# A change to a kernel

A Trainium2 kernel in raw Bass. Each change is traced through the code before it is run; then its result is given, and at the end why.

## The inputs

From the reference program:

~~~python
kernel_name = 'mk_dlrm_tower_d1_rec_r8_a82cc0'
~~~

The reference program's inputs, by name, type and shape:

~~~text
r_dense_features: float32 [2048, 128]
ids: int32 [2048, 26]
tbl_0: float32 [1000, 128]
tbl_1: float32 [1000, 128]
tbl_2: float32 [12500, 128]
tbl_3: float32 [1250, 128]
tbl_4: float32 [125000, 128]
tbl_5: float32 [1250, 128]
tbl_6: float32 [1250, 128]
tbl_7: float32 [1000, 128]
tbl_8: float32 [12500, 128]
tbl_9: float32 [1000, 128]
tbl_10: float32 [12500, 128]
tbl_11: float32 [1000, 128]
tbl_12: float32 [12500, 128]
tbl_13: float32 [1000, 128]
tbl_14: float32 [1000, 128]
tbl_15: float32 [12500, 128]
tbl_16: float32 [1000, 128]
tbl_17: float32 [12500, 128]
tbl_18: float32 [1000, 128]
tbl_19: float32 [1000, 128]
tbl_20: float32 [12500, 128]
tbl_21: float32 [1250, 128]
tbl_22: float32 [12500, 128]
tbl_23: float32 [1000, 128]
tbl_24: float32 [1000, 128]
tbl_25: float32 [1000, 128]
W_top1: float32 [607, 512]
b_top1: float32 [512]
W_top2: float32 [512, 256]
b_top2: float32 [256]
W_top3: float32 [256, 1]
~~~

## The kernel

This version passes the check below.

~~~python
from contextlib import ExitStack
import concourse.bass as bass
from concourse import mybir
F32 = mybir.dt.float32
F32R = mybir.dt.float32r
I32 = mybir.dt.int32
U32 = mybir.dt.uint32
ALU = mybir.AluOpType
ACT = mybir.ActivationFunctionType
P = 128
BATCH = 2048
D = 128
NF = 26
GROUP = 256
NGROUP = BATCH // GROUP
TILES = GROUP // P
NJ, NP = 4, 64
NQ = NP // TILES
SLOTS = NF + 1
ROWS = NJ * SLOTS - 1
VOCAB = [1000, 1000, 12500, 1250, 125000, 1250, 1250, 1000, 12500, 1000, 12500, 1000, 12500,
         1000, 1000, 12500, 1000, 12500, 1000, 1000, 12500, 1250, 12500, 1000, 1000, 1000]
NX = 7
SMALL = 1000
VC = 8
VP = SMALL // VC
PICKED = [f for f in range(NF) if VOCAB[f] == SMALL][:NX]
GATHERED = [f for f in range(NF) if f not in PICKED]
NG = len(GATHERED)
ORDER = GATHERED + PICKED
MAIN = [range(0, 12, 2), range(1, 12, 2)]
REST = [range(12, NF, 2), range(13, NF, 2)]
def runs(slots):
    return sum(NF - s for s in slots)
NMAIN, NREST = [runs(m) for m in MAIN], [runs(r) for r in REST]
CHUNK = [NMAIN[0], NMAIN[1], NP + NREST[1]]
ZCOLS = NMAIN[0] + CHUNK[2]
REST_ROWS = [(0, NP), (NP, CHUNK[2])]
OFF = [runs(MAIN[s % 2][:s // 2]) if s in MAIN[s % 2] else
       NMAIN[0] + NP * (s % 2) + runs(range(REST[s % 2][0], s, 2)) for s in range(NF)]
H1, H2 = 512, 256
M1, M2 = H1 // P, H2 // P
RING = 3
STAGE = 3
HALF = (NX + 1) // 2
TRUNS = [(s, min(4, NG + 1 - s)) for s in range(0, NG + 1, 4)]
TUNITS = [(t, s, n) for t in range(TILES) for s, n in TRUNS]
GUNITS = NP // 4
GTUNITS = [list(range(s, min(s + 8, NF), 2)) for s in range(0, NF, 8)]
PICK_UNITS = [list(range(k, min(k + 2, NX))) for k in range(0, NX, 2)]
FILL = {"G": [0], "L1X": [], "GT": [1, 2], "ZT": [3, 4], "L1": [5], "L2": [6]}
NT = len(TRUNS)
T_FILL = {"L1": range(NT // 2), "L2": range(NT // 2, NT)}
PROLOGUE_T = [range(0), range(0), range(0, 2), range(2, 3), range(3, 4), range(4, NT), range(0)]
LATE = 5
MIDDLE = 2
E0, E1, G0, G1, T0, T1, H0, H1B = range(8)
BANK = {("PICK", u): (E0, E1)[u % 2] for u in range(len(PICK_UNITS))}
BANK |= {("T", u): (T0, T1, G0, G1)[u % 4] for u in range(NT)}
BANK |= {("G", u): (T0, T1, G0, G1)[u % 4] for u in range(GUNITS)}
BANK |= {("T", u): (E0, E1, H0, H1B)[(u - NT) % 4] for u in range(NT, 2 * NT)}
BANK |= {("GT", u): (T0, T1, G0, G1)[u % 4] for u in range(len(GTUNITS))}
BANK |= {("ZT", 0): T0, ("ZT", 1): T1, ("L1", 0): H0, ("L1", 1): H1B, ("L2", 0): H0, ("L2", 1): H1B, ("L3", 0): H0}
USES = list(BANK)
AHEAD = (GUNITS // TILES - 2, GUNITS // TILES - 2)
BEFORE = {use: sum(BANK[o] == BANK[use] for o in USES[:n]) for n, use in enumerate(USES)}
PER_GROUP = [sum(BANK[o] == b for o in USES) for b in range(8)]
FULL_BEFORE = {use: sum(BANK[o] == BANK[use] and o[0] != "PICK" for o in USES[:n]) for n, use in enumerate(USES)}
FULL_PER_GROUP = [sum(BANK[o] == b and o[0] != "PICK" for o in USES) for b in range(8)]
def gram_steps(units):
    steps = []
    for u in units:
        steps += [(v, j) for v, j in ((u, 3), (u - 1, 1), (u, 2), (u - 1, 0)) if v in units]
    return steps + [(units[-1], 1), (units[-1], 0)]
GRAM_STEPS = [gram_steps(range(n)) + gram_steps(range(n, GUNITS)) for n in AHEAD]
def build(nc, dense, idx, rows, gathered_tables, picked_tables, w1p, w1a, w1b, b1, w2, b2, w3,
          ident_in, vid_in, y):
    with ExitStack() as ctx:
        def sb(name, shape, dt=F32):
            return ctx.enter_context(nc.sbuf_tensor(name, shape, dt))
        def sem(name):
            return ctx.enter_context(nc.semaphore(name))
        idx_sb = [sb(f"idx{h}", [P, TILES, NG], U32) for h in (0, 1)]
        dense_sb = [sb(f"dense{h}", [P, TILES, D]) for h in (0, 1)]
        rows_sb = [sb(f"rows{q}", [P, HALF, GROUP], I32) for q in (0, 1)]
        E = sb("E", [P, 2 * TILES, NG, D])
        ET = sb("ET", [P, NP, NJ, SLOTS])
        shared = sb("shared", [P, max(STAGE * VC * D, NF * NP + NJ * ZCOLS)])
        raw = shared[:, 0:STAGE * VC * D].rearrange("p (n m) -> p n m", n=STAGE)
        G = shared[0:ROWS, 0:NF * NP].rearrange("q (f p) -> q f p", p=NP)
        Z = shared[:, NF * NP:NF * NP + NJ * ZCOLS].rearrange("p (j m) -> p j m", j=NJ)
        y_row = sb("y_row", [1, 2, GROUP])
        table_hi = sb("table_hi", [P, NX, VC * D], F32R)
        table_lo = sb("table_lo", [P, NX, VC * D], F32R)
        onehot = sb("onehot", [P, RING, VC, GROUP], F32R)
        zT_hi = sb("zT_hi", [P, len(CHUNK), GROUP], F32R)
        zT_lo = sb("zT_lo", [P, len(CHUNK), GROUP], F32R)
        xT_hi = sb("xT_hi", [P, GROUP], F32R)
        xT_lo = sb("xT_lo", [P, GROUP], F32R)
        h1T = sb("h1T", [P, M1, GROUP])
        h2T = sb("h2T", [P, M2, GROUP])
        ones = sb("ones", [P, 1])
        ident = sb("ident", [P, P])
        vid = sb("vid", [P, VC])
        w1p_hi = sb("w1p_hi", [P, len(CHUNK), H1], F32R)
        w1p_lo = sb("w1p_lo", [P, len(CHUNK), H1], F32R)
        w1d_hi = sb("w1d_hi", [P, H1], F32R)
        w1d_lo = sb("w1d_lo", [P, H1], F32R)
        w1_raw = E[:, 2 * TILES - 1, :, :].rearrange("p a b -> p (a b)")
        w1p_raw = w1_raw[:, 0:len(CHUNK) * H1].rearrange("p (c m) -> p c m", c=len(CHUNK))
        w1a_raw = w1_raw[:, 3 * H1:4 * H1]
        w1b_raw = h1T[:, 0:2, :].rearrange("p a b -> p (a b)")
        w2_sb = sb("w2_sb", [P, M1, H2])
        w3_sb = sb("w3_sb", [P, M2])
        b1_sb = sb("b1_sb", [P, M1])
        b2_sb = sb("b2_sb", [P, M2])
        bank = [ctx.enter_context(nc.psum_tensor(f"bank_{n}", [P, 512], F32))
                for n in ("E0", "E1", "G0", "G1", "T0", "T1", "H0", "H1")]
        consts_loaded = sem("consts_loaded")
        weights_loaded = sem("weights_loaded")
        w1_loaded = sem("w1_loaded")
        idx_loaded = [sem(f"idx_loaded{h}") for h in (0, 1)]
        dense_loaded = [sem(f"dense_loaded{h}") for h in (0, 1)]
        rows_loaded = [sem(f"rows_loaded{q}") for q in (0, 1)]
        raw_loaded = [sem(f"raw_loaded{n}") for n in range(STAGE)]
        gathered = [[sem(f"gathered{n}_{k}") for k in range(len(TRUNS))] for n in range(2 * TILES)]
        hi_ready = sem("hi_ready")
        lo_ready = sem("lo_ready")
        w1d_sum = sem("w1d_sum")
        w1_hi_ready = sem("w1_hi_ready")
        w1_ready = sem("w1_ready")
        z_hi_ready = sem("z_hi_ready")
        x_lo_ready = sem("x_lo_ready")
        onehot_ready = sem("onehot_ready")
        onehot_used = sem("onehot_used")
        bank_full = [sem(f"bank_full{b}") for b in range(8)]
        bank_empty = [sem(f"bank_empty{b}") for b in range(8)]
        pe_turns = sem("pe_turns")
        pool_turns = sem("pool_turns")
        block_copied = sem("block_copied")
        h2_first = sem("h2_first")
        h2_weighted = sem("h2_weighted")
        y_stored = [sem(f"y_stored{h}") for h in (0, 1)]
        block = ctx.enter_context(nc.Block())
        def wait_empty(eng, use, i, h):
            b = BANK[use]
            eng.wait_ge(bank_empty[b], i * (2 * PER_GROUP[b]) + (h * PER_GROUP[b] + BEFORE[use] + 1))
        def wait_copied(eng, uses, i, h):
            for use in {BANK[u]: u for u in uses}.values():
                b = BANK[use]
                eng.wait_ge(bank_empty[b], i * (2 * PER_GROUP[b]) + (h * PER_GROUP[b] + BEFORE[use] + 2))
        def wait_full(eng, use, i, h):
            b = BANK[use]
            n = FULL_PER_GROUP[b]
            eng.wait_ge(bank_full[b], i * (2 * n) + (h * n + FULL_BEFORE[use] + 1))
        def picked(i, h, k):
            return i * (2 * NX) + (h * NX + k + 1)
        def blocks_until(h, step):
            return sum(j > 0 for _, j in GRAM_STEPS[h][:GRAM_STEPS[h].index(step) + 1])
        def zt_main():
            return bank[BANK["ZT", 0]][0:NMAIN[0], :].rearrange("m (j a p) -> m a j p", j=NJ, a=2)
        def zt_rest(a):
            r0, r1 = REST_ROWS[a]
            return bank[BANK["ZT", 1]][r0:r1, :].rearrange("m (j a p) -> m a j p", j=NJ, a=2)[:, a, :, :]
        def dot_units(engine, more):
            return [u for u in range(len(GTUNITS)) if (0 if more else u % 2) == engine]
        def copy_dots(eng, copy, units, i, h):
            for u in units:
                b = BANK["GT", u]
                wait_full(eng, ("GT", u), i, h)
                for k, s in enumerate(GTUNITS[u]):
                    for a in (0, 1):
                        src = bank[b][NP * a:NP * (a + 1), k * NJ * SLOTS:(k + 1) * NJ * SLOTS].rearrange(
                            "p (j f) -> p j f", j=NJ)
                        last = copy(Z[NP * a:NP * (a + 1), :, OFF[s + a]:OFF[s + a] + NF - s - a],
                                    src[:, :, s + a:NF])
                last.then_inc(bank_empty[b], 1)
        def group_no(i, h):
            return i * 2 + h
        def et_slots(tile, s, n):
            return ET[:, NQ * tile:NQ * (tile + 1), :, s:s + n].rearrange("d q j f -> d f j q")
        @block.sync
        def _(sync):
            def load_gather_inputs(i, h):
                g = group_no(i, h)
                sync.dma_start(idx_sb[h][:, :, :],
                               idx[bass.ds(g * TILES, TILES), :, :].rearrange("t p f -> p t f")
                               ).then_inc(idx_loaded[h], 16)
                sync.dma_start(dense_sb[h][:, :, :],
                               dense[bass.ds(g * TILES, TILES), :, :].rearrange("t p d -> p t d")
                               ).then_inc(dense_loaded[h], 16)
            def load_rows(i, h, first=False):
                for q in (0, 1):
                    tables = range(q * HALF, min((q + 1) * HALF, NX))
                    if not first:
                        sync.wait_ge(onehot_ready, picked(i, h - 1, tables[-1]))
                    src = rows[:, tables[0]:tables[-1] + 1, bass.ds(group_no(i, h) * GROUP, GROUP)]
                    sync.dma_start(rows_sb[q][:, 0:len(tables), :], src.to_broadcast([P, len(tables), GROUP])
                                   ).then_inc(rows_loaded[q], 16)
            def load_raw(n):
                if n >= STAGE:
                    sync.wait_ge(lo_ready, n - STAGE + 1)
                src = picked_tables[n].rearrange("(p c) d -> p (c d)", c=VC)
                for a, b in ((0, 112), (112, VP)):
                    sync.dma_start(raw[a:b, n % STAGE, :], src[a:b, :]).then_inc(raw_loaded[n % STAGE], 16)
            load_gather_inputs(0, 0)
            load_raw(0)
            load_rows(0, 0, first=True)
            load_raw(1)
            load_raw(2)
            load_gather_inputs(0, 1)
            for n in range(3, NX):
                load_raw(n)
            load_rows(0, 1)
            with sync.Fori(1, NGROUP // 2) as i:
                for h in (0, 1):
                    wait_full(sync, ("T", len(TUNITS) - 1), i - 1, h)
                    load_gather_inputs(i, h)
                    load_rows(i, h)
            for h in (0, 1):
                sync.wait_ge(y_stored[h], NGROUP // 2 * 16 + 1)
        @block.gpsimd
        def _(pool):
            with pool.Fori(0, NGROUP // 2) as i:
                for h in (0, 1):
                    pool.wait_ge(idx_loaded[h], i * 16 + 16)
                    pool.sem_inc(pool_turns, 1)
                    for t in range(TILES):
                        if (h, t) == (1, TILES - 1):
                            pool.wait_ge(w1_ready, 1)
                        for run, (s, n) in enumerate(TRUNS):
                            for table in range(max(s, 1) - 1, s + n - 1):
                                pool.indirect_dma_start(
                                    out=E[:, h * TILES + t, table, :], out_offset=None,
                                    in_=gathered_tables[table],
                                    in_offset=bass.IndirectOffsetOnAxis(ap=idx_sb[h][:, t, table:table + 1], axis=0),
                                ).then_inc(gathered[h * TILES + t][run], 16)
        @block.tensor
        def _(pe):
            def pick(k, i, h, first=False):
                use = ("PICK", k // 2)
                pe.wait_ge(onehot_ready, picked(i, h, k))
                if k % 2 == 0 and not first:
                    wait_empty(pe, use, i, h)
                for c in range(VC):
                    for part in (table_hi, table_lo):
                        last = nc.tensor.matmul(
                            bank[BANK[use]][:, (k % 2) * GROUP:(k % 2 + 1) * GROUP],
                            part[0:VP, k, c * D:(c + 1) * D], onehot[0:VP, k % RING, c, :],
                            start=(c == 0 and part is table_hi), stop=(c == VC - 1 and part is table_lo))
                last.then_inc(onehot_used, 1)
            def fill(stage, i, h, more):
                if more:
                    transpose_rows(T_FILL.get(stage, ()), i, h + 1)
                    for k in FILL[stage]:
                        pick(k, i, h + 1)
            def transpose_rows(units, i, h):
                i, h = (i + 1, 0) if h == 2 else (i, h)
                for u in units:
                    t, s, n = TUNITS[u]
                    if s == 0:
                        pe.wait_ge(dense_loaded[h], i * 16 + 16)
                    tables = n - (s == 0)
                    pe.wait_ge(gathered[h * TILES + t][s // 4], i * (16 * tables) + 16 * tables)
                    wait_empty(pe, ("T", u), i, h)
                    b = BANK["T", u]
                    for k in range(n):
                        src = dense_sb[h][:, t, :] if s + k == 0 else E[:, h * TILES + t, s + k - 1, :]
                        last = nc.tensor.transpose(bank[b][:, k * P:(k + 1) * P], src, ident[:, :])
                    last.then_inc(bank_full[b], 1)
            def gram(units, i, h):
                for u in units:
                    t, first = divmod(u, GUNITS // TILES)
                    if first == 0:
                        wait_copied(pe, [("T", n) for n, unit in enumerate(TUNITS) if unit[0] == t], i, h)
                    b = BANK["G", u]
                    wait_empty(pe, ("G", u), i, h)
                    if u == 0:
                        wait_copied(pe, [("PICK", n) for n in range(len(PICK_UNITS))], i, h)
                    for k in range(4):
                        p = 4 * u + k
                        last = nc.tensor.matmul(
                            bank[b][0:ROWS, k * NJ * NF:(k + 1) * NJ * NF].rearrange("m (j f) -> m j f", j=NJ),
                            ET[:, p, :, :].rearrange("d j s -> d (j s)")[:, 1:], ET[:, p, :, 0:NF],
                            start=True, stop=True)
                    last.then_inc(bank_full[b], 1)
            def l1_out(m):
                return bank[BANK["L1", m // 2]][:, (m % 2) * GROUP:(m % 2 + 1) * GROUP]
            def group(i, h, more=True):
                gram(range(AHEAD[h]), i, h)
                transpose_rows(range(NT, 2 * NT), i, h)
                gram(range(AHEAD[h], GUNITS), i, h)
                fill("G", i, h, more)
                pe.wait_ge(weights_loaded, 16 * 4)
                pe.wait_ge(w1_ready, 1)
                pe.wait_ge(x_lo_ready, i * 2 + (h + 1))
                for u in (0, 1):
                    wait_empty(pe, ("L1", u), i, h)
                    for m in (2 * u, 2 * u + 1):
                        for n, (w, x) in enumerate(((w1d_hi, xT_hi), (w1d_hi, xT_lo), (w1d_lo, xT_hi))):
                            nc.tensor.matmul(l1_out(m), w[:, m * P:(m + 1) * P], x[:, :],
                                             start=(m % 2 == 0 and n == 0), stop=False)
                fill("L1X", i, h, more)
                wait_copied(pe, [("G", u) for u in range(GUNITS)], i, h)
                for u, slots in enumerate(GTUNITS):
                    b = BANK["GT", u]
                    wait_empty(pe, ("GT", u), i, h)
                    pe.sem_inc(pe_turns, 1)
                    for k, s in enumerate(slots):
                        last = nc.tensor.transpose(bank[b][:, k * NJ * SLOTS:k * NJ * SLOTS + ROWS],
                                                   G[:, s:s + 2, :].rearrange("q f p -> q (f p)"),
                                                   ident[0:ROWS, 0:ROWS])
                    last.then_inc(bank_full[b], 1)
                fill("GT", i, h, more)
                wait_copied(pe, [("GT", u) for u in range(len(GTUNITS))], i, h)
                pe.sem_inc(pe_turns, 1)
                for u, (c0, n) in enumerate(((0, NMAIN[0]), (NMAIN[0], CHUNK[2]))):
                    b = BANK["ZT", u]
                    for j in range(NJ):
                        last = nc.tensor.transpose(bank[b][0:n, j * P:(j + 1) * P], Z[:, j, c0:c0 + n], ident[:, :])
                    last.then_inc(bank_full[b], 1)
                fill("ZT", i, h, more)
                pe.wait_ge(z_hi_ready, i * 4 + (2 * h + 1))
                for m in range(M1):
                    cols = slice(m * P, (m + 1) * P)
                    for c, n in enumerate(CHUNK):
                        if (m, c) == (0, 2):
                            pe.wait_ge(z_hi_ready, i * 4 + (2 * h + 2))
                        for w in (w1p_hi, w1p_lo):
                            nc.tensor.matmul(l1_out(m), w[0:n, c, cols], zT_hi[0:n, c, :], start=False, stop=False)
                    if m == 0:
                        wait_copied(pe, [("ZT", 0), ("ZT", 1)], i, h)
                    for c, n in enumerate(CHUNK):
                        last = nc.tensor.matmul(l1_out(m), w1p_hi[0:n, c, cols], zT_lo[0:n, c, :], start=False,
                                                stop=(m % 2 == 1 and c == len(CHUNK) - 1))
                    if m % 2:
                        last.then_inc(bank_full[BANK["L1", m // 2]], 1)
                fill("L1", i, h, more)
                for u in range(M2):
                    b = BANK["L2", u]
                    for c in range(M1):
                        if u == 0 and c % 2 == 0:
                            wait_copied(pe, [("L1", c // 2)], i, h)
                        last = nc.tensor.matmul(bank[b][:, 0:GROUP], w2_sb[:, c, u * P:(u + 1) * P], h1T[:, c, :],
                                                start=(c == 0), stop=(c == M1 - 1))
                    last.then_inc(bank_full[b], 1)
                fill("L2", i, h, more)
                pe.wait_ge(h2_weighted, i * 2 + (h + 1))
                b = BANK["L3", 0]
                nc.tensor.matmul(bank[b][0:1, 0:GROUP], ones[:, :], h2T[:, 1, :], start=True, stop=True
                                 ).then_inc(bank_full[b], 1)
            for k in range(NX):
                pe.wait_ge(lo_ready, k + 1)
                pick(k, 0, 0, first=(k // 2 < 2))
                if k == 0:
                    pe.wait_ge(consts_loaded, 16 * 2)
                transpose_rows(PROLOGUE_T[k], 0, 0)
            with pe.Fori(0, NGROUP // 2 - 1) as i:
                group(i, 0)
                group(i, 1)
            group(NGROUP // 2 - 1, 0)
            group(NGROUP // 2 - 1, 1, more=False)
        @block.scalar
        def _(act):
            def copy_rows(units, i, h):
                i, h = (i + 1, 0) if h == 2 else (i, h)
                for u in units:
                    if TUNITS[u][1] // 4 % 2:
                        continue
                    t, s, n = TUNITS[u]
                    b = BANK["T", u]
                    wait_full(act, ("T", u), i, h)
                    if s == 0:
                        nc.scalar.activation(xT_hi[:, :].rearrange("d (j t q) -> d j t q", j=NJ, t=TILES)[:, :, t, :],
                                             bank[b][:, 0:P].rearrange("d (j q) -> d j q", j=NJ), ACT.Copy)
                    nc.scalar.activation(et_slots(t, s, n),
                                         bank[b][:, 0:n * P].rearrange("d (f j q) -> d f j q", f=n, j=NJ),
                                         ACT.Copy).then_inc(bank_empty[b], 1)
            def copy_picked(unit, i, h):
                ks = PICK_UNITS[unit]
                b = BANK["PICK", unit]
                act.wait_ge(onehot_used, picked(i, h, ks[-1]))
                s, n = NG + 1 + ks[0], len(ks)
                nc.scalar.activation(ET[:, :, :, s:s + n].rearrange("d p j f -> d f j p"),
                                     bank[b][:, 0:n * GROUP].rearrange("d (f j p) -> d f j p", f=n, j=NJ),
                                     ACT.Copy).then_inc(bank_empty[b], 1)
            def fill(stage, i, h, more):
                if more:
                    copy_rows(T_FILL.get(stage, ()), i, h + 1)
                    for unit, ks in enumerate(PICK_UNITS):
                        if ks[-1] in FILL[stage]:
                            copy_picked(unit, i, h + 1)
            def copy_gram(units, i, h):
                for u, j in gram_steps(units):
                    b = BANK["G", u]
                    rows = SLOTS * j + NF
                    src = bank[b][0:rows, 0:4 * NJ * NF].rearrange("m (k j f) -> m k j f", k=4, j=NJ)
                    if j == NJ - 1:
                        wait_full(act, ("G", u), i, h)
                    else:
                        act.wait_ge(block_copied, i * (2 * (NJ - 1) * GUNITS)
                                    + (h * (NJ - 1) * GUNITS + blocks_until(h, (u, j + 1))))
                    nc.scalar.activation(G[0:rows, :, 4 * u:4 * u + 4].rearrange("m f k -> m k f"), src[:, :, j, :],
                                         ACT.Copy).then_inc(block_copied if j else bank_empty[b], 1)
            def group(i, h, more=True):
                copy_gram(range(AHEAD[h]), i, h)
                copy_rows(range(NT, 2 * NT), i, h)
                copy_gram(range(AHEAD[h], GUNITS), i, h)
                fill("G", i, h, more)
                fill("L1X", i, h, more)
                copy_dots(act, lambda out, in_: nc.scalar.activation(out, in_, ACT.Copy), dot_units(0, more), i, h)
                fill("GT", i, h, more)
                wait_full(act, ("ZT", 0), i, h)
                n = NMAIN[0]
                nc.scalar.activation(zT_hi[0:n, 0:2, :].rearrange("m a (j p) -> m a j p", j=NJ),
                                     zt_main(), ACT.Copy).then_inc(z_hi_ready, 1)
                wait_full(act, ("ZT", 1), i, h)
                for a, (r0, r1) in enumerate(REST_ROWS):
                    last = nc.scalar.activation(zT_hi[r0:r1, 2, :].rearrange("m (j p) -> m j p", j=NJ),
                                                zt_rest(a), ACT.Copy)
                last.then_inc(z_hi_ready, 1)
                fill("ZT", i, h, more)
                b = BANK["L1", 0]
                wait_full(act, ("L1", 0), i, h)
                for m in (0, 1):
                    last = nc.scalar.activation(h1T[:, m, :], bank[b][:, m * GROUP:(m + 1) * GROUP], ACT.Relu,
                                                bias=b1_sb[:, m:m + 1])
                last.then_inc(bank_empty[b], 1)
                fill("L1", i, h, more)
                b = BANK["L2", 0]
                wait_full(act, ("L2", 0), i, h)
                nc.scalar.activation(h2T[:, 0, :], bank[b][:, 0:GROUP], ACT.Relu,
                                     bias=b2_sb[:, 0:1]).then_inc(bank_empty[b], 1)
                fill("L2", i, h, more)
                b = BANK["L3", 0]
                wait_full(act, ("L3", 0), i, h)
                act.wait_ge(y_stored[h], i * 16 + 1)
                nc.scalar.activation(y_row[:, h, :].rearrange("a (t j q) -> a j t q", t=TILES, j=NJ),
                                     bank[b][0:1, 0:GROUP].rearrange("a (j t q) -> a j t q", j=NJ, t=TILES),
                                     ACT.Copy).then_inc(bank_empty[b], 1)
                wait_copied(act, [("L3", 0)], i, h)
                act.dma_start(y[bass.ds(group_no(i, h) * GROUP, GROUP)].rearrange("(a s) -> a s", a=1),
                              y_row[:, h, :]).then_inc(y_stored[h], 16)
            act.dma_start(vid[:, :], vid_in).then_inc(consts_loaded, 16)
            act.dma_start(ident[:, :], ident_in).then_inc(consts_loaded, 16)
            for b in range(8):
                act.sem_inc(bank_empty[b], 1)
            for h in (0, 1):
                act.sem_inc(y_stored[h], 1)
            act.dma_start(b1_sb[:, :], b1).then_inc(weights_loaded, 16)
            act.dma_start(b2_sb[:, :], b2).then_inc(weights_loaded, 16)
            act.dma_start(w3_sb[:, :], w3).then_inc(weights_loaded, 16)
            for n in range(NX):
                act.wait_ge(raw_loaded[n % STAGE], 32 * (n // STAGE + 1))
                nc.scalar.activation(table_hi[0:VP, n, :], raw[0:VP, n % STAGE, :], ACT.Copy).then_inc(hi_ready, 1)
                if n == 1:
                    act.dma_start(w1p_raw[:, :, :], w1p.rearrange("(c p) m -> p c m", p=P)).then_inc(w1_loaded, 16)
                    act.dma_start(w1a_raw, w1a).then_inc(w1_loaded, 16)
                    act.dma_start(w1b_raw, w1b).then_inc(w1_loaded, 16)
                    act.dma_start(w2_sb[:, :, :], w2.rearrange("(c p) m -> p c m", p=P)).then_inc(weights_loaded, 16)
                if n == NX - 2:
                    act.wait_ge(w1_loaded, 16 * 3)
                    nc.scalar.activation(w1p_hi[:, :, :], w1p_raw[:, :, :], ACT.Copy).then_inc(w1_hi_ready, 1)
                for unit, ks in enumerate(PICK_UNITS):
                    if ks[-1] == n - 1:
                        copy_picked(unit, 0, 0)
                if n > 0:
                    copy_rows(PROLOGUE_T[n - 1], 0, 0)
            copy_picked(len(PICK_UNITS) - 1, 0, 0)
            copy_rows(PROLOGUE_T[NX - 1], 0, 0)
            act.wait_ge(w1d_sum, 1)
            nc.scalar.activation(w1d_hi[:, :], w1a_raw, ACT.Copy).then_inc(w1_hi_ready, 1)
            with act.Fori(0, NGROUP // 2 - 1) as i:
                group(i, 0)
                group(i, 1)
            group(NGROUP // 2 - 1, 0)
            group(NGROUP // 2 - 1, 1, more=False)
        @block.vector
        def _(dve):
            def make_onehot(k, i, h, first=False):
                q = k // HALF
                if k % HALF == 0:
                    dve.wait_ge(rows_loaded[q], i * 32 + 16 * (h + 1))
                if k >= RING:
                    dve.wait_ge(onehot_used, picked(i, h, k - RING))
                elif not first:
                    dve.wait_ge(onehot_used, picked(i, h - 1, range(k, NX, RING)[-1]))
                for c in range(VC):
                    last = nc.vector.tensor_scalar(onehot[0:VP, k % RING, c, :], rows_sb[q][0:VP, k % HALF, :],
                                                   vid[0:VP, c:c + 1], None, op0=ALU.is_equal)
                last.then_inc(onehot_ready, 1)
            def copy_rows(units, i, h):
                i, h = (i + 1, 0) if h == 2 else (i, h)
                for u in units:
                    if TUNITS[u][1] // 4 % 2 == 0:
                        continue
                    t, s, n = TUNITS[u]
                    b = BANK["T", u]
                    wait_full(dve, ("T", u), i, h)
                    nc.vector.tensor_copy(et_slots(t, s, n),
                                          bank[b][:, 0:n * P].rearrange("d (f j q) -> d f j q", f=n, j=NJ)
                                          ).then_inc(bank_empty[b], 1)
            def group(i, h, more=True):
                if more:
                    for k in range(MIDDLE):
                        make_onehot(k, i, h + 1)
                copy_rows(range(NT, 2 * NT), i, h)
                wait_copied(dve, [("T", u) for u, (_, s, _) in enumerate(TUNITS) if s == 0], i, h)
                nc.vector.tensor_tensor(xT_lo[:, :].rearrange("d (j p) -> d j p", j=NJ),
                                        ET[:, :, :, 0].rearrange("d p j -> d j p"),
                                        xT_hi[:, :].bitcast(F32).rearrange("d (j p) -> d j p", j=NJ),
                                        op=ALU.subtract).then_inc(x_lo_ready, 1)
                if more:
                    for k in range(MIDDLE, LATE):
                        make_onehot(k, i, h + 1)
                copy_dots(dve, nc.vector.tensor_copy, dot_units(1, more), i, h)
                dve.wait_ge(z_hi_ready, i * 4 + (2 * h + 1))
                n = NMAIN[0]
                nc.vector.tensor_tensor(zT_lo[0:n, 0:2, :].rearrange("m a (j p) -> m a j p", j=NJ), zt_main(),
                                        zT_hi[0:n, 0:2, :].bitcast(F32).rearrange("m a (j p) -> m a j p", j=NJ),
                                        op=ALU.subtract).then_inc(bank_empty[BANK["ZT", 0]], 1)
                dve.wait_ge(z_hi_ready, i * 4 + (2 * h + 2))
                for a, (r0, r1) in enumerate(REST_ROWS):
                    last = nc.vector.tensor_tensor(zT_lo[r0:r1, 2, :].rearrange("m (j p) -> m j p", j=NJ), zt_rest(a),
                                                   zT_hi[r0:r1, 2, :].bitcast(F32).rearrange("m (j p) -> m j p", j=NJ),
                                                   op=ALU.subtract)
                last.then_inc(bank_empty[BANK["ZT", 1]], 1)
                if more:
                    for k in range(LATE, NX):
                        make_onehot(k, i, h + 1)
                b = BANK["L1", 1]
                wait_full(dve, ("L1", 1), i, h)
                for m in (2, 3):
                    last = nc.vector.tensor_scalar(h1T[:, m, :], bank[b][:, (m - 2) * GROUP:(m - 1) * GROUP],
                                                   b1_sb[:, m:m + 1], 0.0, op0=ALU.add, op1=ALU.max)
                last.then_inc(bank_empty[b], 1)
                if more:
                    copy_rows(T_FILL["L1"], i, h + 1)
                wait_copied(dve, [("L2", 0)], i, h)
                nc.vector.tensor_scalar(h2T[:, 0, :], h2T[:, 0, :], w3_sb[:, 0:1], None, op0=ALU.mult
                                        ).then_inc(h2_first, 1)
                b = BANK["L2", 1]
                wait_full(dve, ("L2", 1), i, h)
                nc.vector.tensor_scalar(h2T[:, 1, :], bank[b][:, 0:GROUP], b2_sb[:, 1:2], 0.0,
                                        op0=ALU.add, op1=ALU.max).then_inc(bank_empty[b], 1)
                dve.wait_ge(h2_first, i * 2 + (h + 1))
                wait_copied(dve, [("L2", 1)], i, h)
                nc.vector.scalar_tensor_tensor(h2T[:, 1, :], h2T[:, 1, :], w3_sb[:, 1:2], h2T[:, 0, :],
                                               op0=ALU.mult, op1=ALU.add).then_inc(h2_weighted, 1)
                if more:
                    copy_rows(T_FILL["L2"], i, h + 1)
            nc.vector.memset(ones[:, :], 1.0)
            dve.wait_ge(consts_loaded, 32)
            for n in range(NX):
                make_onehot(n, 0, 0, first=True)
                dve.wait_ge(hi_ready, n + 1)
                nc.vector.tensor_tensor(table_lo[0:VP, n, :], raw[0:VP, n % STAGE, :],
                                        table_hi[0:VP, n, :].bitcast(F32), op=ALU.subtract).then_inc(lo_ready, 1)
                if n > 0:
                    copy_rows(PROLOGUE_T[n - 1], 0, 0)
            copy_rows(PROLOGUE_T[NX - 1], 0, 0)
            dve.wait_ge(w1_loaded, 16 * 3)
            nc.vector.tensor_tensor(w1a_raw, w1a_raw, w1b_raw, op=ALU.add).then_inc(w1d_sum, 1)
            dve.wait_ge(lo_ready, NX)
            nc.vector.memset(Z[:, :, :], 0.0)
            dve.wait_ge(w1_hi_ready, 1)
            nc.vector.tensor_tensor(w1p_lo[:, :, :], w1p_raw[:, :, :], w1p_hi[:, :, :].bitcast(F32), op=ALU.subtract)
            dve.wait_ge(w1_hi_ready, 2)
            nc.vector.tensor_tensor(w1d_lo[:, :], w1a_raw, w1d_hi[:, :].bitcast(F32),
                                    op=ALU.subtract).then_inc(w1_ready, 1)
            with dve.Fori(0, NGROUP // 2 - 1) as i:
                group(i, 0)
                group(i, 1)
            group(NGROUP // 2 - 1, 0)
            group(NGROUP // 2 - 1, 1, more=False)
def _pair_row(a, b):
    f, g = min(a, b), max(a, b)
    return D + NF + f * (2 * NF - f - 1) // 2 + g - f - 1
def kernel(**inputs):
    import numpy as np
    import concourse.bacc as bacc
    from concourse.bass_utils import run_bass_kernel_spmd
    ids = np.ascontiguousarray(inputs["ids"])
    w1 = np.ascontiguousarray(inputs["W_top1"])
    w1p = np.zeros((len(CHUNK) * P, H1), w1.dtype)
    for a in range(NF):
        pairs = [D + ORDER[b] if a == 0 else _pair_row(ORDER[a - 1], ORDER[b]) for b in range(a, NF)]
        if a in MAIN[a % 2]:
            first = P * (a % 2) + OFF[a]
        else:
            first = 2 * P + OFF[a] - NMAIN[0]
        w1p[first:first + len(pairs)] = w1[pairs]
    vid = (VC * np.arange(P)[:, None] + np.arange(VC)[None, :]).astype(np.float32)
    host = {
        "dense": np.ascontiguousarray(inputs["r_dense_features"]).reshape(BATCH // P, P, D),
        "idx": np.ascontiguousarray(ids[:, GATHERED]).reshape(BATCH // P, P, NG),
        "rows": np.ascontiguousarray(ids[:, PICKED].T.reshape(NX, NGROUP, TILES, NJ, NQ).transpose(0, 1, 3, 2, 4)
                                     ).reshape(1, NX, BATCH),
        "w1p": w1p,
        "w1a": np.ascontiguousarray(w1[:D]),
        "w1b": np.ascontiguousarray(w1[-D:]),
        "b1": np.ascontiguousarray(np.asarray(inputs["b_top1"]).reshape(M1, P).T),
        "w2": np.ascontiguousarray(inputs["W_top2"]),
        "b2": np.ascontiguousarray(np.asarray(inputs["b_top2"]).reshape(M2, P).T),
        "w3": np.ascontiguousarray(np.asarray(inputs["W_top3"]).reshape(M2, P).T),
        "ident": np.eye(P, dtype=np.float32),
        "vid": vid,
    }
    for f in range(NF):
        host[f"tbl_{f}"] = np.ascontiguousarray(inputs[f"tbl_{f}"])
    nc = bacc.Bacc("TRN2", target_bir_lowering=False, num_devices=1)
    ap = {k: nc.dram_tensor(f"in_{k}", a.shape, mybir.dt.from_np(a.dtype), kind="ExternalInput").ap()
          for k, a in host.items()}
    y = nc.dram_tensor("y", (BATCH,), F32, kind="ExternalOutput").ap()
    build(nc, ap["dense"], ap["idx"].bitcast(U32), ap["rows"],
          [ap[f"tbl_{f}"] for f in GATHERED], [ap[f"tbl_{f}"] for f in PICKED],
          ap["w1p"], ap["w1a"], ap["w1b"], ap["b1"], ap["w2"], ap["b2"], ap["w3"], ap["ident"], ap["vid"], y)
    r = run_bass_kernel_spmd(nc, [{f"in_{k}": a for k, a in host.items()}], core_ids=[0])
    return r.results[0]["y"].reshape(BATCH, 1)
~~~

## The check

Each version is built for the chip and then run in the instruction-level simulator with its race detector on. The run must end, and the outputs must be finite and agree with the reference within bounds. A version can fail by a data race, a semaphore race, a deadlock, NaN or inf, wrong values, a read of memory that it has not written, or a refusal by the build. The simulator fills memory that was never written with NaN and refuses most reads of bytes that still belong to an earlier tile.

## Change 1, to the kernel above

~~~diff
--- before.py
+++ after.py
@@ -82,14 +82,14 @@
             return ctx.enter_context(nc.semaphore(name))
         idx_sb = [sb(f"idx{h}", [P, TILES, NG], U32) for h in (0, 1)]
         dense_sb = [sb(f"dense{h}", [P, TILES, D]) for h in (0, 1)]
-        rows_sb = [sb(f"rows{q}", [P, HALF, GROUP], I32) for q in (0, 1)]
+        rows_sb = [sb(f"rows{q}", [P, n, GROUP], I32) for q, n in enumerate((HALF, NX - HALF))]
         E = sb("E", [P, 2 * TILES, NG, D])
         ET = sb("ET", [P, NP, NJ, SLOTS])
-        shared = sb("shared", [P, max(STAGE * VC * D, NF * NP + NJ * ZCOLS)])
+        shared = sb("shared", [P, max(STAGE * VC * D, NF * NP + NJ * ZCOLS + 2 * GROUP)])
         raw = shared[:, 0:STAGE * VC * D].rearrange("p (n m) -> p n m", n=STAGE)
         G = shared[0:ROWS, 0:NF * NP].rearrange("q (f p) -> q f p", p=NP)
         Z = shared[:, NF * NP:NF * NP + NJ * ZCOLS].rearrange("p (j m) -> p j m", j=NJ)
-        y_row = sb("y_row", [1, 2, GROUP])
+        y_row = shared[0:1, NF * NP + NJ * ZCOLS:NF * NP + NJ * ZCOLS + 2 * GROUP].rearrange("a (h s) -> a h s", h=2)
         table_hi = sb("table_hi", [P, NX, VC * D], F32R)
         table_lo = sb("table_lo", [P, NX, VC * D], F32R)
         onehot = sb("onehot", [P, RING, VC, GROUP], F32R)
@@ -97,8 +97,10 @@
         zT_lo = sb("zT_lo", [P, len(CHUNK), GROUP], F32R)
         xT_hi = sb("xT_hi", [P, GROUP], F32R)
         xT_lo = sb("xT_lo", [P, GROUP], F32R)
-        h1T = sb("h1T", [P, M1, GROUP])
-        h2T = sb("h2T", [P, M2, GROUP])
+        h1T_hi = sb("h1T_hi", [P, M1, GROUP], F32R)
+        h1T_lo = sb("h1T_lo", [P, M1, GROUP], F32R)
+        h1T = shared[:, 0:M1 * GROUP].rearrange("p (m s) -> p m s", m=M1)
+        h2T = shared[:, M1 * GROUP:(M1 + M2) * GROUP].rearrange("p (m s) -> p m s", m=M2)
         ones = sb("ones", [P, 1])
         ident = sb("ident", [P, P])
         vid = sb("vid", [P, VC])
@@ -109,8 +111,11 @@
         w1_raw = E[:, 2 * TILES - 1, :, :].rearrange("p a b -> p (a b)")
         w1p_raw = w1_raw[:, 0:len(CHUNK) * H1].rearrange("p (c m) -> p c m", c=len(CHUNK))
         w1a_raw = w1_raw[:, 3 * H1:4 * H1]
-        w1b_raw = h1T[:, 0:2, :].rearrange("p a b -> p (a b)")
-        w2_sb = sb("w2_sb", [P, M1, H2])
+        w2_raw = E[:, 2 * TILES - 2, 0:M1 * H2 // D, :].rearrange("p a b -> p (a b)").rearrange(
+            "p (c m) -> p c m", c=M1)
+        w1b_raw = E[:, 2 * TILES - 2, M1 * H2 // D:M1 * H2 // D + H1 // D, :].rearrange("p a b -> p (a b)")
+        w2_hi = sb("w2_hi", [P, M1, H2], F32R)
+        w2_lo = sb("w2_lo", [P, M1, H2], F32R)
         w3_sb = sb("w3_sb", [P, M2])
         b1_sb = sb("b1_sb", [P, M1])
         b2_sb = sb("b2_sb", [P, M2])
@@ -119,6 +124,7 @@
         consts_loaded = sem("consts_loaded")
         weights_loaded = sem("weights_loaded")
         w1_loaded = sem("w1_loaded")
+        w2_loaded = sem("w2_loaded")
         idx_loaded = [sem(f"idx_loaded{h}") for h in (0, 1)]
         dense_loaded = [sem(f"dense_loaded{h}") for h in (0, 1)]
         rows_loaded = [sem(f"rows_loaded{q}") for q in (0, 1)]
@@ -129,8 +135,12 @@
         w1d_sum = sem("w1d_sum")
         w1_hi_ready = sem("w1_hi_ready")
         w1_ready = sem("w1_ready")
+        w2_hi_ready = sem("w2_hi_ready")
+        w2_ready = sem("w2_ready")
         z_hi_ready = sem("z_hi_ready")
         x_lo_ready = sem("x_lo_ready")
+        h1_hi_ready = sem("h1_hi_ready")
+        h1_whole = sem("h1_whole")
         onehot_ready = sem("onehot_ready")
         onehot_used = sem("onehot_used")
         bank_full = [sem(f"bank_full{b}") for b in range(8)]
@@ -157,6 +167,8 @@
             return i * (2 * NX) + (h * NX + k + 1)
         def blocks_until(h, step):
             return sum(j > 0 for _, j in GRAM_STEPS[h][:GRAM_STEPS[h].index(step) + 1])
+        def l1_out(m):
+            return bank[BANK["L1", m // 2]][:, (m % 2) * GROUP:(m % 2 + 1) * GROUP]
         def zt_main():
             return bank[BANK["ZT", 0]][0:NMAIN[0], :].rearrange("m (j a p) -> m a j p", j=NJ, a=2)
         def zt_rest(a):
@@ -226,8 +238,9 @@
                     pool.wait_ge(idx_loaded[h], i * 16 + 16)
                     pool.sem_inc(pool_turns, 1)
                     for t in range(TILES):
-                        if (h, t) == (1, TILES - 1):
+                        if (h, t) == (1, 0):
                             pool.wait_ge(w1_ready, 1)
+                            pool.wait_ge(w2_ready, 1)
                         for run, (s, n) in enumerate(TRUNS):
                             for table in range(max(s, 1) - 1, s + n - 1):
                                 pool.indirect_dma_start(
@@ -284,14 +297,12 @@
                             ET[:, p, :, :].rearrange("d j s -> d (j s)")[:, 1:], ET[:, p, :, 0:NF],
                             start=True, stop=True)
                     last.then_inc(bank_full[b], 1)
-            def l1_out(m):
-                return bank[BANK["L1", m // 2]][:, (m % 2) * GROUP:(m % 2 + 1) * GROUP]
             def group(i, h, more=True):
                 gram(range(AHEAD[h]), i, h)
                 transpose_rows(range(NT, 2 * NT), i, h)
                 gram(range(AHEAD[h], GUNITS), i, h)
                 fill("G", i, h, more)
-                pe.wait_ge(weights_loaded, 16 * 4)
+                pe.wait_ge(weights_loaded, 16 * 3)
                 pe.wait_ge(w1_ready, 1)
                 pe.wait_ge(x_lo_ready, i * 2 + (h + 1))
                 for u in (0, 1):
@@ -336,13 +347,23 @@
                     if m % 2:
                         last.then_inc(bank_full[BANK["L1", m // 2]], 1)
                 fill("L1", i, h, more)
+                pe.wait_ge(w2_ready, 1)
                 for u in range(M2):
                     b = BANK["L2", u]
+                    cols = slice(u * P, (u + 1) * P)
+                    for c in range(M1):
+                        if u == 0 and c % 2 == 0:
+                            pe.wait_ge(h1_hi_ready, i * 4 + (2 * h + c // 2 + 1))
+                        if c == 0:
+                            wait_empty(pe, ("L2", u), i, h)
+                        for w in (w2_hi, w2_lo):
+                            nc.tensor.matmul(bank[b][:, 0:GROUP], w[:, c, cols], h1T_hi[:, c, :],
+                                             start=(c == 0 and w is w2_hi), stop=False)
                     for c in range(M1):
                         if u == 0 and c % 2 == 0:
                             wait_copied(pe, [("L1", c // 2)], i, h)
-                        last = nc.tensor.matmul(bank[b][:, 0:GROUP], w2_sb[:, c, u * P:(u + 1) * P], h1T[:, c, :],
-                                                start=(c == 0), stop=(c == M1 - 1))
+                        last = nc.tensor.matmul(bank[b][:, 0:GROUP], w2_hi[:, c, cols], h1T_lo[:, c, :],
+                                                start=False, stop=(c == M1 - 1))
                     last.then_inc(bank_full[b], 1)
                 fill("L2", i, h, more)
                 pe.wait_ge(h2_weighted, i * 2 + (h + 1))
@@ -420,12 +441,11 @@
                                                 zt_rest(a), ACT.Copy)
                 last.then_inc(z_hi_ready, 1)
                 fill("ZT", i, h, more)
-                b = BANK["L1", 0]
-                wait_full(act, ("L1", 0), i, h)
-                for m in (0, 1):
-                    last = nc.scalar.activation(h1T[:, m, :], bank[b][:, m * GROUP:(m + 1) * GROUP], ACT.Relu,
-                                                bias=b1_sb[:, m:m + 1])
-                last.then_inc(bank_empty[b], 1)
+                for u in (0, 1):
+                    wait_full(act, ("L1", u), i, h)
+                    for m in (2 * u, 2 * u + 1):
+                        last = nc.scalar.activation(h1T_hi[:, m, :], l1_out(m), ACT.Relu, bias=b1_sb[:, m:m + 1])
+                    last.then_inc(h1_hi_ready, 1)
                 fill("L1", i, h, more)
                 b = BANK["L2", 0]
                 wait_full(act, ("L2", 0), i, h)
@@ -457,7 +477,7 @@
                     act.dma_start(w1p_raw[:, :, :], w1p.rearrange("(c p) m -> p c m", p=P)).then_inc(w1_loaded, 16)
                     act.dma_start(w1a_raw, w1a).then_inc(w1_loaded, 16)
                     act.dma_start(w1b_raw, w1b).then_inc(w1_loaded, 16)
-                    act.dma_start(w2_sb[:, :, :], w2.rearrange("(c p) m -> p c m", p=P)).then_inc(weights_loaded, 16)
+                    act.dma_start(w2_raw, w2.rearrange("(c p) m -> p c m", p=P)).then_inc(w2_loaded, 16)
                 if n == NX - 2:
                     act.wait_ge(w1_loaded, 16 * 3)
                     nc.scalar.activation(w1p_hi[:, :, :], w1p_raw[:, :, :], ACT.Copy).then_inc(w1_hi_ready, 1)
@@ -470,6 +490,8 @@
             copy_rows(PROLOGUE_T[NX - 1], 0, 0)
             act.wait_ge(w1d_sum, 1)
             nc.scalar.activation(w1d_hi[:, :], w1a_raw, ACT.Copy).then_inc(w1_hi_ready, 1)
+            act.wait_ge(w2_loaded, 16)
+            nc.scalar.activation(w2_hi[:, :, :], w2_raw, ACT.Copy).then_inc(w2_hi_ready, 1)
             with act.Fori(0, NGROUP // 2 - 1) as i:
                 group(i, 0)
                 group(i, 1)
@@ -528,12 +550,18 @@
                 if more:
                     for k in range(LATE, NX):
                         make_onehot(k, i, h + 1)
-                b = BANK["L1", 1]
-                wait_full(dve, ("L1", 1), i, h)
-                for m in (2, 3):
-                    last = nc.vector.tensor_scalar(h1T[:, m, :], bank[b][:, (m - 2) * GROUP:(m - 1) * GROUP],
-                                                   b1_sb[:, m:m + 1], 0.0, op0=ALU.add, op1=ALU.max)
-                last.then_inc(bank_empty[b], 1)
+                for u in (0, 1):
+                    wait_full(dve, ("L1", u), i, h)
+                    for m in (2 * u, 2 * u + 1):
+                        last = nc.vector.tensor_scalar(h1T[:, m, :], l1_out(m), b1_sb[:, m:m + 1], 0.0,
+                                                       op0=ALU.add, op1=ALU.max)
+                    last.then_inc(h1_whole, 1)
+                    dve.wait_ge(h1_whole, i * 4 + (2 * h + u + 1))
+                    dve.wait_ge(h1_hi_ready, i * 4 + (2 * h + u + 1))
+                    half = slice(2 * u, 2 * u + 2)
+                    nc.vector.tensor_tensor(h1T_lo[:, half, :], h1T[:, half, :],
+                                            h1T_hi[:, half, :].bitcast(F32), op=ALU.subtract
+                                            ).then_inc(bank_empty[BANK["L1", u]], 1)
                 if more:
                     copy_rows(T_FILL["L1"], i, h + 1)
                 wait_copied(dve, [("L2", 0)], i, h)
@@ -568,6 +596,9 @@
             dve.wait_ge(w1_hi_ready, 2)
             nc.vector.tensor_tensor(w1d_lo[:, :], w1a_raw, w1d_hi[:, :].bitcast(F32),
                                     op=ALU.subtract).then_inc(w1_ready, 1)
+            dve.wait_ge(w2_hi_ready, 1)
+            nc.vector.tensor_tensor(w2_lo[:, :, :], w2_raw, w2_hi[:, :, :].bitcast(F32),
+                                    op=ALU.subtract).then_inc(w2_ready, 1)
             with dve.Fori(0, NGROUP // 2 - 1) as i:
                 group(i, 0)
                 group(i, 1)
~~~

### Trace

1. Hunks in order.
- `rows_sb`: sized 4 and 3 tables.
- `shared` grows; `y_row` moves to its tail, and `h1T` and `h2T` move to columns 0..1535, over `G`.
- New F32R tensors `h1T_hi`, `h1T_lo`, `w2_hi`, `w2_lo`.
- `w2_raw` and `w1b_raw` live in `E` tile 2.
- New semaphores `w2_loaded`, `w2_hi_ready`, `w2_ready`, `h1_hi_ready`, `h1_whole`.
- `l1_out` moves to the outer scope.
- Pool waits for both weights at `(h, t) == (1, 0)`.
- PE: `weights_loaded` threshold 48; L2 uses three split products.
- ACT: `h1T_hi` from both L1 banks; w2 load and rounding.
- DVE: `h1T` from both L1 banks, then `h1T_lo`; `w2_lo` in the prologue.

2. Space, bytes per partition. NG=19; NMAIN=126, 120; NREST=56, 49; CHUNK[2]=113; ZCOLS=239. `shared` = max(3072, 1664+956+512=3132) words = 12528 bytes. Total: idx 304, dense 2048, rows 7168, E 38912, ET 27648, shared 12528, tables 57344, onehot 24576, zT 6144, xT 2048, h1T_hi/lo 8192, ones/ident/vid 548, w1p 12288, w1d 4096, w2 8192, small weights 32. The sum is 212068. The Trainium skill's SBUF page leaves about 208 KiB, so about 760 remain. Rounding the few small tensors up adds less than that. It fits.

3. `rows_sb[1]` has 3 tables. The load covers tables 4..6 with `0:len(tables)` = 0:3, and `make_onehot` indexes k%4 = 0, 1, 2. No index leaves the tensor.

4. Does the moved raw weight collide with gathers? `w2_raw` is `E[:, 2, 0:8, :]`, 1024 words = 4*256. `w1b_raw` is tables 8..11, 512 words. Pool first writes tile 2 at (1,0), behind `w1_ready` and `w2_ready`. `w1_ready` follows the `w1d_sum` that read `w1b_raw`; `w2_ready` follows `w2_hi_ready` and the DVE read of `w2_raw`. Those accesses are ordered.

5. Can those waits form a cycle? The prologue needs `PROLOGUE_T` units 0..4, all tile 0, so only `E` tile 0. Pool gathers tiles 0 and 1 before the waits. ACT waits for `w1d_sum`, then `w2_loaded`; DVE waits for `w1_hi_ready` 2, then `w2_hi_ready` 1. None of them needs a tile-2 gather, hence no cycle.

6. Weight counts: b1, b2 and w3 give 48, matching `16 * 3`. `w1_loaded` stays at three DMAs. `w2_loaded` has one DMA and waits for 16. PE waits for `w2_ready` before L2, and that follows both w2 writes.

7. Does `h1T` overwrite live `G`? `G` is columns 0..1663 on 107 partitions. DVE writes `h1T` after `wait_full(L1)`, and PE posts that after the GT transposes that read `G`. The reverse edge: ACT's `copy_gram` in the next group comes after its `wait_full(("L3", 0))`. L3 follows `h2_weighted`, which follows DVE's reads of `h1T` and `h2T`, and L3 itself reads `h2T[:, 1, :]`. Both directions are closed.

8. `y_row` occupies words 2620..3131, past `Z` (1664..2619) and over raw stage 2 up to 3071. PE needs every `lo_ready` before group 0, and ACT writes `y_row` only after L3. Rewriting a half waits for i*16+1 on `y_stored[h]`. The alias is ordered.

9. L2 counts. At i=0,h=0 PE needs `h1_hi_ready` 1 and 2; at h=1, 3 and 4; at i=1,h=0, 5 and 6; at i=3,h=1, 15 and 16. ACT adds four per i. `h1_whole` has the same arithmetic. `bank_empty` for L1 now comes once per bank from the DVE subtraction, which has waited for ACT's hi write. `wait_empty(L2, u)` therefore sees both readers finished. ACT's L2,0 increment comes after L2's full, so H0's increments are ordered.

10. L2 flags and values: `start` is true only at c=0 with `w2_hi`, and `stop` only on the last lo product. The bank holds one 256-column group. The sum is hi·hi + lo·hi + hi·lo, omitting only lo·lo. `h1T_hi` is rewritten next group after a later L1 full, behind PE's L2 reads. The values hold.

11. Who reads an L1 bank? ACT: `wait_full(act, ("L1", u), i, h)` then `activation(h1T_hi[:, m, :], l1_out(m), ...)`. DVE: `wait_full(dve, ("L1", u), i, h)` then `tensor_scalar(h1T[:, m, :], l1_out(m), ...)`. For u=0 both use H0, columns 0..255 then 256..511, on all 128 partitions, released by the same `bank_full` increment.

12. Does anything order these two reads? DVE's `dve.wait_ge(h1_hi_ready, ...)` stands after its `tensor_scalar` pair, and `h1_whole` is waited on only by DVE. ACT waits for nothing from DVE. The removed code gave H0 to ACT and H1B to DVE; ZT reads have `z_hi_ready` between ACT and DVE. The new pair has no such edge.

13. Would they overlap in time? At (0,0), ACT comes from its ZT fill and DVE from its one-hots for k=5,6, while PE runs m=0 and m=1 with nine split products each before posting H0 full. Both can then be parked at the same threshold and start together. H1B for u=1 repeats the pattern, as does each later group. The Trainium skill's PSUM page says two engines on one bank and quadrant collide even when both only read, with wrong reader data and an error. These are such reads.

14. Operand legality elsewhere: ACT and DVE may read PSUM; `h1T_lo` takes two SBUF inputs both starting at partition 0; the F32R operands follow the rounding writes into F32R tensors. Nothing is refused on these lines.

15. Space, aliases, counts and arithmetic are closed. The remaining fault is the unordered ACT and DVE pair on H0, first reached in group (0,0), then on H1B. The forecast is a PSUM bank conflict; the doubt is whether the detector counts read against read, since no data hazard exists between them.

Verdict before the run: it fails with a data race (chance of passing: 42 in 100).

### Result

The version failed with a data race.

~~~text
PsumBankConflict: PSUM bank conflict (core 0): Activation READ(bank_H0) and the earlier DVE READ(bank_H0) both use PSUM bank 6, partitions 0-31, and nothing orders them: the earlier instruction is DVE instruction #135 and engine Activation is only synchronized with DVE instructions through #117.
Prior Instruction I-3617 : DVE TensorScalarPtr out=[dt.float32@shared_set+256:[[3132, 128], [1, 256]]] in=[dt.float32@bank_H0_set+256:[[512, 128], [1, 256]], dt.float32@b1_sb_set+1:[[4, 128], [1, 1]], 0] op0=AluOpType.add reverse0=False op1=AluOpType.max reverse1=False apply_transpose=False is_tensor_scalar_addr=False is_scalar_tensor_tensor=False is_tensor_tensor_scan=False negate_second_output=False  update:S[h1_whole]++1
Current Instruction I-2613 : ACT Activation wait:S[bank_full6]>=R[Activation_tmp_2610] out=[dt.float32r@h1T_hi_set:[[1024, 128], [1, 256]]] in=[dt.float32@bank_H0_set:[[512, 128], [1, 256]], dt.float32@b1_sb_set:[[4, 128], [1, 1]], 1, 0] func=ActivationFunctionType.Relu 
~~~

## Trying a fix

Step 12 found it. `bank_H0` is L1 bank u=0: DVE #135 is its m=1 `tensor_scalar`, Activation I-2613 its m=0 read, and Activation knows DVE only through #117. The repair must put ACT's `h1_hi_ready` before DVE's first read, for both banks.

~~~diff
--- before.py
+++ after.py
@@ -553,4 +553,5 @@
                 for u in (0, 1):
                     wait_full(dve, ("L1", u), i, h)
+                    dve.wait_ge(h1_hi_ready, i * 4 + (2 * h + u + 1))
                     for m in (2 * u, 2 * u + 1):
                         last = nc.vector.tensor_scalar(h1T[:, m, :], l1_out(m), b1_sb[:, m:m + 1], 0.0,
@@ -558,5 +559,4 @@
                     last.then_inc(h1_whole, 1)
                     dve.wait_ge(h1_whole, i * 4 + (2 * h + u + 1))
-                    dve.wait_ge(h1_hi_ready, i * 4 + (2 * h + u + 1))
                     half = slice(2 * u, 2 * u + 2)
                     nc.vector.tensor_tensor(h1T_lo[:, half, :], h1T[:, half, :],
~~~

Each DVE read of H0 or H1B now follows both ACT reads of that bank, and the later subtraction still follows the same count. ACT reaches `h1_hi_ready` waiting only on PE posts that precede it, so no cycle appears. Counts and space stay as they were. The remaining risk is a second fault hidden behind the first, in the `shared` aliases or the L2 operands; the traced orderings make that unlikely. Chance of passing: 88 in 100.

The patched version passed the check.

The pass confirms that the added order removes the conflict on both L1 banks; the patched version was not run on a chip. The patch cures the fault and gives up ACT and DVE reading one bank together. Three phrases are too strong. "Must put" is not so: DVE first, with ACT waiting for `h1_whole`, would order the reads too. "Waiting only on PE posts" overlooks `act.wait_ge(block_copied, ...)` and `act.wait_ge(y_stored[h], ...)`. "Each DVE read of H0 or H1B" holds for the L1 results only: DVE also reads H1B in `copy_rows` and for L2 with u=1, where ACT does not read it.

## Why change 1 failed

The deciding rule, on the Trainium skill's PSUM page, goes by bank and quadrant and counts reads against reads. The passing kernel gave H0 to ACT alone and H1B to DVE alone for the L1 results.

A chip would be harmed when the reads overlap: that page reports `PSUM_COLLISION` and wrong reader data for ScalarE and VectorE reads.

The trace in hindsight. Steps 11 to 13 decided it, by the true cause. Step 12 has one false phrase, "ACT waits for nothing from DVE": the prologue has `act.wait_ge(w1d_sum, 1)`, and L1's `bank_full` comes after PE's wait for the ZT copies, so the message shows synchronization through #117. What is missing is only an edge covering the L1 reads. The recounts hold: 212068 bytes with about 760 left, 3132 words in `shared`, nine products per m, thresholds 15 and 16 at i=3, h=1. Step 2's claim that rounding fits was an estimate; the build producing a program settles it. Step 15's doubt is settled: the detector does count two reads on disjoint columns. The patched version's pass agrees with the trace's view that this was the remaining fault.

To carry over. When a change makes a second engine read or write a PSUM bank, look for an order between the two engines' accesses wherever they share a bank and a quadrant, reads against reads included. A shared "full" semaphore releases both engines and does not order one against the other, and disjoint columns do not help.
